# A change to a kernel

A Trainium2 kernel in raw Bass for eight cores. Each change is traced through the code before it is run; then its result is given, and at the end why.

## The inputs

From the reference program:

~~~python
kernel_name = 'mk_sandwich_d1_jaxref_1024_9f56c7'
def setup_inputs(seed: int = 0):
    np.random.seed(seed)
    _w = jnp.asarray
    def _L0_attn_setup():
        import jax, jax.numpy as jnp
        import numpy as np
        EPS = 1e-06
        def _phi(x):
            return jax.nn.elu(x) + 1.0
        key = jax.random.key(seed)
        k1, k2, k3, k4, k5 = jax.random.split(key, 5)
        B, S, H, Dh = (4, 4096, 16, 64)
        E = H * Dh
        query = jax.random.normal(k1, (B, S, E), dtype=jnp.float32)
        scale = 1.0 / np.sqrt(Dh)
        Wq = jax.random.normal(k2, (H, Dh, Dh), dtype=jnp.float32) * scale
        Wk = jax.random.normal(k3, (H, Dh, Dh), dtype=jnp.float32) * scale
        Wv = jax.random.normal(k4, (H, Dh, Dh), dtype=jnp.float32) * scale
        Wo = jax.random.normal(k5, (E, E), dtype=jnp.float32) * (1.0 / np.sqrt(E))
        return {'query': query, 'Wq': Wq, 'Wk': Wk, 'Wv': Wv, 'Wo': Wo}
    _L0_attn_in = _L0_attn_setup()
    def _L0_ffn_setup():
        import jax, jax.numpy as jnp
        import numpy as np
        D_MODEL = 1024
        key = jax.random.key(seed)
        k_x, k_w, k_a1, k_a2 = jax.random.split(key, 4)
        x = jax.random.normal(k_x, (4, 2048, D_MODEL), dtype=jnp.float32)
        weight = jax.random.normal(k_w, (D_MODEL, D_MODEL), dtype=jnp.float32) * 0.02
        aux_weight1 = jax.random.normal(k_a1, (D_MODEL, D_MODEL), dtype=jnp.float32) * 0.02
        aux_weight2 = jax.random.normal(k_a2, (D_MODEL, D_MODEL), dtype=jnp.float32) * 0.02
        bias = jnp.zeros((D_MODEL,), dtype=jnp.float32)
        return {'x': x, 'weight': weight, 'aux_weight1': aux_weight1, 'aux_weight2': aux_weight2, 'bias': bias}
    _L0_ffn_in = _L0_ffn_setup()
    _d = {
        "L0_attn_query": _L0_attn_in["query"],
        "L0_attn_Wq": _L0_attn_in["Wq"],
        "L0_attn_Wk": _L0_attn_in["Wk"],
        "L0_attn_Wv": _L0_attn_in["Wv"],
        "L0_attn_Wo": _L0_attn_in["Wo"],
        "L0_ffn_weight": _L0_ffn_in["weight"],
        "L0_ffn_aux_weight1": _L0_ffn_in["aux_weight1"],
        "L0_ffn_aux_weight2": _L0_ffn_in["aux_weight2"],
        "L0_ffn_bias": _L0_ffn_in["bias"],
    }
    _x0 = _d["L0_attn_query"]
    _d["L0_attn_query"] = jax.random.normal(jax.random.fold_in(jax.random.key(seed), 1), (16, 2048, 1024), dtype=_x0.dtype)
    del _x0
    return _d
~~~

## The kernel

This version passes the check below. Parts that the changes do not touch are left out, as marked.

~~~python
import numpy as np
import concourse.bass as bass
import concourse.mybir as mybir
from concourse.bass_utils import run_bass_kernel_spmd
from contextlib import ExitStack
F32 = mybir.dt.float32
BF16 = mybir.dt.bfloat16
AF = mybir.ActivationFunctionType
ALU = mybir.AluOpType
D = 1024
NCH = 8
NCORES = 8
SEQ_PER_CORE = 2
SEQLEN = 2048
NT = SEQLEN // 128
NG = SEQ_PER_CORE * NT
ROWS = SEQ_PER_CORE * SEQLEN
# ... lines 18 to 20 left out
B0 = 24
SLOTS = B0 + NG + 3
FIRST_Q = 8
FIRST_P = 16
NSTAGE = 2 * NCH
def k_tile(T):
    if 0 <= T < B0 + 4:
        return T
    return T - 2 if B0 + 6 <= T < B0 + 10 else None
def q_at(T):
    s = T - B0
# ... lines 32 to 36 left out
def den_at(T):
    s = T - B0
    if T == 17:
        return 0
    return s // 4 + 1 if s % 4 == 0 and 0 <= s <= 24 else None
def scale_at(T):
    s = T - B0
    if T in (21, 22):
        return 0, T - 21
    return (s // 4 + 1, s % 4 - 2) if 0 <= s < 28 and s % 4 >= 2 else None
def kv_at(T):
    s = T - B0
    if T < B0:
# ... lines 50 to 52 left out
def b_tile(T):
    return T - B0 if B0 <= T < B0 + NG else None
def b_tiles(T):
    s = T - B0
    if s == NG - 2:
        return [NG - 2, NG - 1]
    return [s] if 0 <= s < NG - 2 else []
def build_nc():
# ... lines 61 to 65 left out
    wo_d = nc.dram_tensor("wo", [D, D], F32, kind="ExternalInput").ap()
    wt_d = nc.dram_tensor("wt", [D, D], F32, kind="ExternalInput").ap()
# ... lines 68 to 71 left out
    y_d = nc.dram_tensor("y", [ROWS, D], F32, kind="ExternalOutput").ap()
    rden_d = nc.dram_tensor("rden_scratch", [NG // 4, 16, 512], BF16).ap()
    A = nc.alloc_sbuf_tensor
# ... lines 75 to 78 left out
    eye_b = A("eye_b", [128, 128], BF16)
# ... lines 80 to 90 left out
    x1_b = [late[:, i * D:(i + 1) * D] for i in range(5)]
    t_b = [late[:, (5 + i) * D:(6 + i) * D] for i in range(2)]
    xn2_b = [big_aq[:, (14 + i) * D:(15 + i) * D] for i in range(2)]
    xn2t_b = [A(f"xn2t_b{i}", [128, D], BF16) for i in range(2)]
    xa_b = [first.bitcast(F32)[:, i * D:(i + 1) * D] for i in range(3)]
    xn_b = [first[:, (6 + i) * D:(7 + i) * D] for i in range(2)] + [A("xn_b2", [128, D], BF16)[:]]
# ... lines 97 to 101 left out
    rdbc_b = A("rdbc_b", [128, NCH * 512], BF16)
    junk_b = A("junk_b", [128, D], BF16)
    bias_b = xb_b[(NSTAGE + 1) % 3]
# ... lines 105 to 114 left out
    nm1_s = A("nm1_s", [128, NG], F32)
    bn_s = [A(f"bn_s{i}", [128, 12], F32) for i in range(2)]
    ag_s = [A(f"ag_s{i}", [128, 2], F32) for i in range(2)]
    sw_s = [A(f"sw_s{i}", [128, 1], F32) for i in range(2)]
    nw_s = [A(f"nw_s{i}", [128, 1], F32) for i in range(2)]
    ve_s = A("ve_s", [128, 4], F32)
    r1_s = [A(f"r1_s{i}", [128, 1], F32) for i in range(2)]
    ss_s = [A(f"ss_s{i}", [128, 4], F32) for i in range(2)]
    r2_s = [A(f"r2_s{i}", [128, 1], F32) for i in range(2)]
    r3_s = [A(f"r3_s{i}", [128, 1], F32) for i in range(2)]
    mb3_s = [A(f"mb3_s{i}", [128, 1], F32) for i in range(2)]
    r4_s = [A(f"r4_s{i}", [128, 1], F32) for i in range(2)]
    mb4_s = [A(f"mb4_s{i}", [128, 1], F32) for i in range(2)]
    PS_K = nc.alloc_psum_tensor("PS_K", [128, D], F32)
    PS_G = nc.alloc_psum_tensor("PS_G", [128, D], F32)
# ... lines 130 to 143 stand in the diff
    def rows(g):
        return slice(g * 128, (g + 1) * 128)
    with ExitStack() as st:
        def sem(name):
            return st.enter_context(nc.semaphore(name))
        s_xa = [sem(f"xa_loaded{i}") for i in range(3)]
# ... lines 150 to 157 stand in the diff
        g_const = sem("pool_const")
        g_s = sem("pool_small")
        g_xn = sem("pool_xn")
        g_w = sem("pool_weight_centred")
        g_r2 = sem("pool_r2")
# ... lines 163 to 168 stand in the diff
        v_ag = sem("dve_ag")
        v_kf = sem("dve_kf")
        v_gz = sem("dve_gz")
# ... lines 172 to 181 stand in the diff
        a_rk = sem("act_relu_k")
        a_ex = sem("act_exp_k")
        a_rl = sem("act_relu_q")
        a_eq = sem("act_exp_q")
        a_gt = sem("act_gt")
        a_kvt = sem("act_kvt")
        a_kv = sem("act_kv_half")
        a_den = sem("act_den")
        a_s2 = sem("act_ss2")
        a_s3 = sem("act_ss3")
# ... lines 192 to 197 stand in the diff
        p_kvt = sem("pe_kvt")
        p_qp = sem("pe_q_piece")
        p_pp = sem("pe_p_piece")
        p_kv = sem("pe_kv_half")
        p_q = sem("pe_q")
        p_d = sem("pe_den")
        p_a = sem("pe_a")
        p_h = sem("pe_h")
        st.enter_context(nc.allow_low_precision(
            "deliberate bf16 matmul-operand casts; fp32 accumulation and elementwise math"))
        st.enter_context(nc.allow_non_contiguous_dma("broadcasts and small spreads"))
        block = st.enter_context(nc.Block())
        def xb_index(g):
            return NSTAGE + 2 + g
# ... lines 212 to 216 left out
        def _(e):
# ... lines 218 to 220 left out
            def stage(n):
                if n >= 3:
                    e.wait_ge(g_w, n - 2)
                elif n == 2:
                    e.wait_ge(v_w, 2)
                src, i = wt_d if n < NCH else wo_d, n + 1
                e.dma_start(out=xb_b[i % 3][:], in_=src[rows(n % NCH), :]).then_inc(s_xb[i % 3], 16)
            def load_bias():
                e.wait_ge(g_w, NSTAGE - 2)
                e.dma_start(out=bias_b[:], in_=bias_d.broadcast_to([128, D])
                            ).then_inc(s_xb[(NSTAGE + 1) % 3], 16)
            def load_b(g):
                n = xb_index(g)
                if g < 2:
                    e.wait_ge(g_w, NSTAGE - 1 + g)
                elif g == 2:
                    e.wait_ge(v_p, 2 * NCH)
# ... lines 238 to 257 stand in the diff
                    e.wait_ge(v_rd, b)
                e.dma_start(out=den_r[:], in_=den_s.rearrange("h (a b) -> h a b", b=64)
                            ).then_inc(s_den, 16)
            def keep(b):
# ... lines 262 to 270 stand in the diff
            for T in range(-1, SLOTS):
                s = T - B0
# ... lines 273 to 283 stand in the diff
                    load_bias()
                if T in (NSTAGE, NSTAGE + 1):
# ... lines 286 to 298 stand in the diff
        def _(e):
            n_small = [0]
            def small(inst):
                inst.then_inc(g_s, 1)
                n_small[0] += 1
            def settle():
                e.wait_ge(g_s, n_small[0])
            def load(name, dst, src):
                e.dma_start(out=dst, in_=src).then_inc(s_w[name], 16)
            def big(name, dst, src):
                load(name, dst.rearrange("p (c n) -> p c n", c=NCH),
                     src.rearrange("(c p) n -> p c n", p=128))
            def rstd(k, dst, var, scale):
                ve = ve_s[:, k:k + 1]
                small(e.tensor_scalar(ve, var, scale, float(EPS_LN), ALU.mult, ALU.add))
                settle()
                return e.tensor_tensor(dst, ve, pw_s[:], ALU.pow)
            def norm1(g):
# ... lines 317 to 319 left out
                small(e.tensor_scalar(nm1_s[:, g:g + 1], ag_s[j][:, 0:1], -1.0, 0.0,
                                      ALU.mult, ALU.add))
# ... lines 322 to 325 left out
                e.tensor_scalar(xn_b[g % 3], xa_b[g % 3], nm1_s[:, g:g + 1], r1_s[j][:],
                                ALU.add, ALU.mult).then_inc(g_xn, 1)
            def centre(n):
                j = n % 2
                e.wait_ge(a_sw, n + 1)
                small(e.tensor_scalar(nw_s[j][:], sw_s[j][:], -1.0 / D, 0.0, ALU.mult, ALU.add))
# ... lines 332 to 334 left out
                e.tensor_scalar(chunk(dst, n % NCH, D), xb_b[(n + 1) % 3][:], nw_s[j][:], 1.0,
                                ALU.add, ALU.mult).then_inc(g_w, 1)
            def rstd4(g):
                j = g % 2
                e.wait_ge(a_s4, g + 1)
                if g >= 2:
                    e.wait_ge(v_y, g - 1)
                rstd(3, r4_s[j][:], ss_s[j][:, 3:4], 1.0 / D ** 3).then_inc(g_r4, 1)
            def shift4(g):
                j = g % 2
                e.wait_ge(g_r4, g + 1)
                small(e.tensor_scalar(mb4_s[j][:], ss_s[j][:, 2:3], r4_s[j][:], -1.0 / D,
                                      ALU.mult, ALU.mult))
                settle()
                e.wait_ge(a_s3, g + 1)
# ... lines 350 to 355 stand in the diff
                if g >= 2:
                    e.wait_ge(v_x1, g - 1)
                if g:
                    e.wait_ge(g_r2, g)
                rstd(1, r2_s[j][:], ss_s[j][:, 0:1], 1.0 / D).then_inc(g_r2, 1)
            def norm3(g):
                j = g % 2
                e.wait_ge(a_s3, g + 1)
                small(rstd(2, r3_s[j][:], ss_s[j][:, 1:2], 1.0 / D))
                settle()
                small(e.tensor_scalar(mb3_s[j][:], nm1_s[:, g:g + 1], r3_s[j][:], float(ALPHA),
# ... lines 367 to 373 stand in the diff
            e.memset(ones_b[:], 1.0).then_inc(g_const, 1)
            big("a1", big_a1, a1_d)
            load("wq", wq_b[:], wq_d)
            load("wv", wv_b[:], wv_d)
            big("a2", a2_b, a2_d)
            e.wait_ge(g_const, 2)
            norm1(0)
            for T in range(SLOTS):
                s = T - B0
                if T < B0 and k_tile(T + 1) is not None:
# ... lines 384 to 394 stand in the diff
                for g in b_tiles(T)[:1]:
# ... lines 396 to 420 stand in the diff
                    i = mm(chunk(PS_K, c), xnt[:, c * SEQLEN + t * 128:c * SEQLEN + (t + 1) * 128],
                           chunk(wk_b, c), True, True)
                i.then_inc(p_k, 1)
                k_free[0] = (a_ex, g + 1)
            def gram(g):
                t = g % NT
                e.wait_ge(v_kf, g + 1)
                if g == NT:
                    e.wait_ge(v_gz, 1)
                for c in range(NCH):
                    for k in range(2):
                        hs = slice(c * 128 + 64 * k, c * 128 + 64 * (k + 1))
                        mm(PS_G[64 * k:64 * (k + 1), c * 64:(c + 1) * 64], kf_b[g % 2][:, hs],
                           xn_b[g % 3][:, hs], t == 0 and c == 0, t == NT - 1)
                for c in range(NCH):
                    i = mm(PS_G[:, 512 + c:513 + c], chunk(kf_b[g % 2], c), ones_b[:, 0:1],
                           t == 0 and c == 0, t == NT - 1)
                i.then_inc(p_g, 1)
# ... lines 439 to 445 stand in the diff
            def kv_t(seq):
                e.wait_ge(a_gt, seq + 1)
# ... lines 448 to 460 stand in the diff
                        e.wait_ge((a_kv, v_kv)[h], n)
                    mm(ps_kv[seq][:, h * 512:(h + 1) * 512], chunk(gt_b, c),
                       chunk(wo_b, c, D)[:, h * 512:(h + 1) * 512], True, True).then_inc(p_kv, 1)
            def q_half(i, h):
                if i == 0 and h == 0:
                    e.wait_ge(s_w["a1"], 16)
                    e.wait_ge(g_w, NCH)
                if i:
                    e.wait_ge(v_q, 2 * i - 1 + h)
                for k in range(NCH):
                    r = mm(PS_H[:, h * 512:(h + 1) * 512],
                           chunk(big_a1, k, D)[:, i * 128:(i + 1) * 128],
                           chunk(big_wt, k, D)[:, h * 512:(h + 1) * 512], k == 0, k == NCH - 1)
                r.then_inc(p_qp, 1)
            def p_half(i, h):
                if i == 0:
                    e.wait_ge(s_w["a2"], 16)
                    e.wait_ge(v_q, 2 * NCH)
                else:
                    e.wait_ge(v_p, 2 * i - 1 + h)
                for k in range(NCH):
                    r = mm(PS_H[:, h * 512:(h + 1) * 512],
                           chunk(q_b, k, D)[:, i * 128:(i + 1) * 128],
                           chunk(a2_b, k, D)[:, h * 512:(h + 1) * 512], k == 0, k == NCH - 1)
# ... lines 485 to 492 stand in the diff
                for c2 in range(2):
                    c = 2 * p + c2
                    r = mm(chunk(PS_K, c2, 512), chunk(wq_b, c),
                           xnt[:, c * SEQLEN + b * 512:c * SEQLEN + (b + 1) * 512], True, True)
                r.then_inc(p_q, 1)
                k_free[0] = (a_eq, i + 1)
            def den(b, s):
                e.wait_ge(v_qf, 4 * b + 4)
                e.wait_ge(v_gz, b // 4 + 1)
                if b == 0:
                    e.wait_ge(a_xt, NT)
                elif s < 3:
                    e.wait_ge(v_p, 2 * NCH)
                else:
                    e.wait_ge(a_t, s - 2)
                for c in range(NCH):
                    r = mm(ps_den(b), chunk(zblk_b, c, 16), chunk(qf_b[b % 3], c, 512),
                           c == 0, c == NCH - 1)
                r.then_inc(p_d, 1)
            def attend(g):
# ... lines 513 to 524 stand in the diff
                        r = mm(ps_att(g)[:, h * 512:(h + 1) * 512], qf_b[b % 3][:, lo:lo + 128],
# ... lines 526 to 534 stand in the diff
                        e.wait_ge(a_t, g - 1)
                    elif g == NG - 9:
# ... lines 537 to 544 stand in the diff
                           chunk(p_b, c, D)[:, h * 512:(h + 1) * 512], c == 0, c == NCH - 1)
                if h:
                    r.then_inc(p_h, 1)
            e.wait_ge(v_w, 2)
            for T in range(SLOTS):
# ... lines 550 to 558 stand in the diff
                if FIRST_Q <= T < FIRST_Q + NCH:
                    q_half(T - FIRST_Q, 0)
                if FIRST_P <= T < FIRST_P + NCH:
                    p_half(T - FIRST_P, 0)
                if T == 18 or s == 12:
# ... lines 564 to 581 stand in the diff
                    if k_tile(T) is not None:
                        k_feat(k_tile(T))
                    if last is not None:
                        gram(last)
                else:
                    if last is not None:
                        gram(last)
                    if k_tile(T) is not None:
                        k_feat(k_tile(T))
                if len(steps) > 1:
                    q_step(steps[1])
                if T == 17 or s == 11:
                    gram_t(seq)
                if T == 17:
                    den(0, s)
        @block.vector
        def _(e):
            def stats1(g):
                j = g % 2
                wait_xa(e, g)
                if g >= 2:
                    e.wait_ge(g_xn, g - 1)
                e.bn_stats(bn_s[j][:, 0:6], xa_b[g % 3][:, 0:512])
                e.bn_stats(bn_s[j][:, 6:12], xa_b[g % 3][:, 512:1024]).then_inc(v_bn, 1)
                e.wait_ge(v_bn, g + 1)
                e.bn_aggr(ag_s[j][:], bn_s[j][:]).then_inc(v_ag, 1)
            def kf(g):
                j = g % 2
                e.wait_ge(a_ex, g + 1)
# ... lines 611 to 616 stand in the diff
                dst = chunk(qf_b[i // 4 % 3], i % 4, D)
                e.scalar_tensor_tensor(dst, exq_b[i % 2][:], 1.0, dst, ALU.min, ALU.add
                                       ).then_inc(v_qf, 1)
            def gram_out(seq):
                e.wait_ge(p_g, (seq + 1) * NT)
                if seq:
                    e.wait_ge(p_gt, seq)
                    e.wait_ge(p_d, 4 * seq)
                for k in range(2):
                    e.tensor_copy(
                        bass.AP(gblk_b, 64 * k * 1025, [[1024, 64], [128, NCH], [1, 64]]),
                        bass.AP(PS_G, 64 * k * 1024, [[1024, 64], [64, NCH], [1, 64]]))
                    i = e.tensor_copy(bass.AP(zblk_b, 64 * k * 128 + k, [[128, 64], [18, NCH]]),
                                      bass.AP(PS_G, 64 * k * 1024 + 512, [[1024, 64], [1, NCH]]))
                i.then_inc(v_gz, 1)
            def q_out(i, h):
                hs = slice(h * 512, (h + 1) * 512)
                e.wait_ge(p_qp, 2 * i + h + 1)
                e.tensor_copy(chunk(q_b, i, D)[:, hs], PS_H[:, hs]).then_inc(v_q, 1)
            def p_out(i, h):
                hs = slice(h * 512, (h + 1) * 512)
                e.wait_ge(p_pp, 2 * i + h + 1)
                if i == 0:
                    wait_xb(e, NSTAGE + 1)
                e.scalar_tensor_tensor(chunk(p_b, i, D)[:, hs], bias_b[:, hs], 1.0 / (ALPHA * D),
                                       PS_H[:, hs], ALU.mult, ALU.add).then_inc(v_p, 1)
            def kv_out(seq, c):
                e.wait_ge(p_kv, 2 * (seq * NCH + c) + 2)
                e.tensor_copy(chunk(kv_b[seq], c, D)[:, 512:1024], ps_kv[seq][:, 512:1024]
                              ).then_inc(v_kv, 1)
            def recip(b):
                e.wait_ge(s_den, 16 * (b + 1))
                if b:
                    e.wait_ge(s_rden, 16 * b)
                e.reciprocal(rden_r[:], den_r[:]).then_inc(v_rd, 1)
            def scale_q(b, half):
                e.wait_ge(s_rdbc, 32 * (b + 1))
                e.wait_ge(p_d, b + 1)
                for p in (2 * half, 2 * half + 1):
                    e.tensor_tensor(chunk(qf_b[b % 3], p, D), chunk(qf_b[b % 3], p, D),
                                    chunk(rdbc_b, p, D), ALU.mult).then_inc(v_q2, 1)
            def resid(g):
                e.wait_ge(p_a, g + 1)
                wait_xb(e, xb_index(g))
                e.wait_ge(g_r2, g + 1)
                if g >= 5:
                    e.wait_ge(s_out[g % 5], 16 * (g // 5))
                e.scalar_tensor_tensor(x1_b[g % 5], ps_att(g)[:], r2_s[g % 2][:],
                                       xb_b[xb_index(g) % 3][:], ALU.mult, ALU.add
                                       ).then_inc(v_x1, 1)
            def finish(g):
                e.wait_ge(g_x1, g + 1)
# ... lines 669 to 674 stand in the diff
            e.wait_ge(s_w["eye"], 16)
            e.tensor_copy(eye_b[:], eye_f[:]).then_inc(v_w, 1)
            stats1(0)
            wait_xb(e, 0)
            e.tensor_copy(wk_b[:], xb_b[0][:]).then_inc(v_w, 1)
            e.wait_ge(v_const, 3)
            for T in range(SLOTS):
                s = T - B0
# ... lines 683 to 692 stand in the diff
                if FIRST_Q <= T < FIRST_Q + NCH:
                    q_out(T - FIRST_Q, 0)
                if FIRST_P <= T < FIRST_P + NCH:
                    p_out(T - FIRST_P, 0)
                if T < B0 and k_tile(T - 1) is not None:
                    kf(k_tile(T - 1))
                if kvs[0] is not None:
# ... lines 700 to 705 stand in the diff
                    q_out(T - FIRST_Q, 1)
                if FIRST_P <= T < FIRST_P + NCH:
# ... lines 708 to 720 stand in the diff
                if len(q_at(T)) > 1:
                    qf(q_at(T)[1])
        @block.scalar
        def _(e):
            def load_a(g):
# ... lines 726 to 740 stand in the diff
                    e.wait_ge(*last_junk[0])
                return junk_b[:]
# ... lines 743 to 750 stand in the diff
                if n >= 2:
                    e.wait_ge(g_w, n - 1)
                e.activation(junk(), xb_b[(n + 1) % 3][:], AF.Identity,
                             accum_out=sw_s[n % 2][:]).then_inc(a_sw, 1)
                last_junk[0] = (a_sw, n + 1)
            def phi_k(g):
                e.wait_ge(p_k, g + 1)
                if g >= 2:
                    e.wait_ge(p_g, g - 1)
                    e.wait_ge(v_kf, g - 1)
                e.activation(kf_b[g % 2][:], PS_K[:], AF.Relu).then_inc(a_rk, 1)
                e.activation(ex_b[g % 2][:], PS_K[:], AF.Exp).then_inc(a_ex, 1)
            def phi_q(i):
                b = i // 4
                e.wait_ge(p_q, i + 1)
                if b >= 3:
                    e.wait_ge(p_a, 4 * (b - 2))
                e.activation(chunk(qf_b[b % 3], i % 4, D), PS_K[:], AF.Relu).then_inc(a_rl, 1)
# ... lines 769 to 771 left out
            def gram_t_out(seq):
# ... lines 773 to 775 left out
                e.activation(gt_b[:], ps_gt[seq], AF.Copy).then_inc(a_gt, 1)
            def kv_t_out(seq):
                e.wait_ge(p_kvt, seq + 1)
                e.wait_ge(a_gt, seq + 1)
                e.activation(gt_b[:], ps_kv[seq][:], AF.Copy).then_inc(a_kvt, 1)
            def kv_out(seq, c):
                e.wait_ge(p_kv, 2 * (seq * NCH + c) + 1)
                if seq and c == 0:
                    e.wait_ge(p_g, NG)
                e.activation(chunk(kv_b[seq], c, D)[:, 0:512], ps_kv[seq][:, 0:512], AF.Copy
                             ).then_inc(a_kv, 1)
            def den_out(b):
# ... lines 788 to 790 left out
                e.activation(den_s[:], ps_den(b), AF.Identity, bias=epsa_s[0:16, :]
                             ).then_inc(a_den, 1)
            def tanh(g):
                j = g % 2
                e.wait_ge(p_h, g + 1)
                if g >= 2:
                    e.wait_ge(v_y, g - 1)
                e.activation(t_b[j], ps_ffn(g)[:], AF.Tanh, accum_out=ss_s[j][:, 2:3]).then_inc(a_t, 1)
            def square4(g):
                j = g % 2
                e.wait_ge(a_t, g + 1)
                if g >= 2:
                    e.wait_ge(g_r4, g - 1)
                e.activation(junk(), t_b[j], AF.Square, bias=ss_s[j][:, 2:3], scale=-float(D),
                             accum_out=ss_s[j][:, 3:4]).then_inc(a_s4, 1)
                last_junk[0] = (a_s4, g + 1)
            def square2(g):
# ... lines 808 to 811 left out
                e.activation(junk(), ps_att(g)[:], AF.Square, accum_out=ss_s[j][:, 0:1]
                             ).then_inc(a_s2, 1)
                last_junk[0] = (a_s2, g + 1)
            def square3(g):
                j = g % 2
                e.wait_ge(v_x1, g + 1)
                if g >= 2:
                    e.wait_ge(g_xn2, g - 1)
                e.activation(junk(), x1_b[g % 5], AF.Square, bias=nm1_s[:, g:g + 1],
                             accum_out=ss_s[j][:, 1:2]).then_inc(a_s3, 1)
                last_junk[0] = (a_s3, g + 1)
            for g in range(3):
                load_a(g)
            e.wait_ge(v_const, 3)
            e.activation(warm_s[:], epsa_s[:], AF.Exp)
            for T in range(SLOTS):
                s = T - B0
# ... lines 829 to 838 stand in the diff
                if b_tile(T - 3) is not None and k_tile(T - 1) is None:
                    square4(s - 3)
                for g in b_tiles(T)[:1]:
                    square2(g)
                if b_tile(T - 3) is not None and k_tile(T - 1) is not None:
                    square4(s - 3)
                if den_at(T) is not None and T >= B0:
                    den_out(den_at(T))
                if T == 18 or s == 12:
                    kv_t_out(seq)
                if kvs[0] is not None:
                    kv_out(seq, kvs[0])
                if q_at(T):
                    phi_q(q_at(T)[0])
                if T < NSTAGE:
                    weight_sums(T)
                if kvs[1] is not None:
                    kv_out(seq, kvs[1])
                for g in b_tiles(T)[:1]:
# ... lines 858 to 864 stand in the diff
                    phi_q(q_at(T)[1])
                if T == 17 or s == 11:
# ... lines 867 to 874 stand in the diff
    f32 = np.float32
    x = np.ascontiguousarray(np.asarray(L0_attn_query, dtype=f32))
    Wq = np.asarray(L0_attn_Wq, dtype=f32)
    Wk = np.asarray(L0_attn_Wk, dtype=f32)
    Wv = np.asarray(L0_attn_Wv, dtype=f32)
    wq = np.zeros((128, NCH, 128), dtype=f32)
    wk = np.zeros((128, NCH, 128), dtype=f32)
    wv = np.zeros((128, NCH, 128), dtype=f32)
    for c in range(NCH):
        for k in range(2):
            s = slice(64 * k, 64 * k + 64)
            wq[s, c, s] = Wq[2 * c + k]
            wk[s, c, s] = Wk[2 * c + k]
# ... lines 888 to 914 left out
~~~

## The check

Each version is built for the chip and then run in the instruction-level simulator with its race detector on. The run must end, and the outputs must be finite and agree with the reference within bounds. A version can fail by a data race, a semaphore race, a deadlock, NaN or inf, wrong values, a read of memory that it has not written, or a refusal by the build. The simulator fills memory that was never written with NaN and refuses most reads of bytes that still belong to an earlier tile.

## Change 1, to the kernel above

~~~diff
--- before.py
+++ after.py
@@ -130,14 +130,26 @@
     PS_A = nc.alloc_psum_tensor("PS_A", [128, D], F32)
     PS_H = nc.alloc_psum_tensor("PS_H", [128, D], F32)
     ps_t = [PS_A[:, i * 512:(i + 1) * 512].bitcast(BF16) for i in range(2)]
-    ps_gt = [ps_t[0], PS_G[:, 0:512].bitcast(BF16)]
+    ps_th = [PS_H[:, i * 512:(i + 1) * 512].bitcast(BF16) for i in range(2)]
+    ps_tg = PS_G[:, 0:512].bitcast(BF16)
+    ps_gt = [ps_t[0], ps_tg]
     ps_kv = [PS_A, PS_G]
     def ps_att(g):
         return PS_G if g > NT and g % 2 else PS_A
     def ps_ffn(g):
         return PS_K if g >= NG - 10 and g % 2 else PS_H
     def ps_den(b):
-        return (PS_A if b == 0 else PS_H)[0:16, 512:1024]
+        return PS_A[0:16, 512:1024] if b == 0 else PS_H[0:16, 0:512]
+    def ps_turn(g):
+        if g < NT:
+            return ps_t[g % 2]
+        if g < B0:
+            return ps_t[0]
+        return ps_th[1 if g in (B0, B0 + 6) else 0]
+    def ps_turn2(g):
+        if g < NT:
+            return ps_th[1]
+        return ps_tg if ps_att(g) is PS_G else ps_t[0]
     xnt3 = xnt.rearrange("p (c n) -> p c n", c=NCH)
     def chunk(buf, c, n=128):
         return buf[:, c * n:(c + 1) * n]
@@ -150,8 +162,7 @@
         s_xb = [sem(f"xb_loaded{i}") for i in range(3)]
         s_out = [sem(f"out_stored{i}") for i in range(5)]
         s_w = {n: sem(f"loaded_{n}") for n in ("eye", "wq", "wv", "a1", "a2")}
-        s_ta = [sem(f"xn_transposed{i}") for i in range(2)]
-        s_t2 = [sem(f"xn2_transposed{i}") for i in range(2)]
+        s_last = sem("last_half_stored")
         s_den = sem("den_spread")
         s_rden = sem("rden_stored")
         s_rdbc = sem("rden_broadcast")
@@ -163,6 +174,7 @@
         g_xn2 = sem("pool_xn2")
         g_r4 = sem("pool_r4")
         g_x1 = sem("pool_x1_shifted")
+        g_m4 = sem("pool_last_mean")
         v_const = sem("dve_const")
         v_w = sem("dve_eye_wk")
         v_bn = sem("dve_bn")
@@ -172,10 +184,13 @@
         v_q = sem("dve_q_piece")
         v_p = sem("dve_p_piece")
         v_kv = sem("dve_kv_half")
+        v_t2 = sem("dve_xn2t")
         v_qf = sem("dve_qf")
         v_rd = sem("dve_rden")
         v_q2 = sem("dve_qf_scaled")
         v_x1 = sem("dve_x1")
+        v_c4 = sem("dve_last_centred")
+        v_yh = sem("dve_last_half")
         v_y = sem("dve_y")
         a_xt = sem("act_xnt")
         a_sw = sem("act_weight_sums")
@@ -192,6 +207,7 @@
         a_t = sem("act_tanh")
         a_s4 = sem("act_ss4")
         p_t1 = sem("pe_t1")
+        p_t2 = sem("pe_t2")
         p_k = sem("pe_k")
         p_g = sem("pe_g")
         p_gt = sem("pe_gt")
@@ -238,20 +254,6 @@
                 else:
                     e.wait_ge(v_x1, g - 2)
                 e.dma_start(out=xb_b[n % 3][:], in_=x_d[rows(g), :]).then_inc(s_xb[n % 3], 16)
-            def turn_a(g):
-                t = g % NT
-                e.wait_ge(g_xn, g + 1)
-                e.wait_ge(p_q, t // 4 * 4 + 4)
-                e.wait_ge(p_k, t + 1 if t < 2 else g - 1)
-                e.dma_start_transpose(out=xnt3[:, :, t * 128:(t + 1) * 128], in_=xn_b[g % 3]
-                                      ).then_inc(s_ta[g % 2], 16)
-            def turn2(g):
-                j = g % 2
-                e.wait_ge(g_xn2, g + 1)
-                if g >= 2:
-                    e.wait_ge(p_h, g - 1)
-                e.dma_start_transpose(out=xn2t_b[j].rearrange("p (c n) -> p c n", c=NCH),
-                                      in_=xn2_b[j]).then_inc(s_t2[j], 16)
             def spread(b):
                 e.wait_ge(a_den, b + 1)
                 if b:
@@ -262,9 +264,25 @@
                 e.wait_ge(v_rd, b + 1)
                 e.dma_start(out=rden_d[b].rearrange("h (a b) -> (h a) b", b=64), in_=rden_r[:]
                             ).then_inc(s_rden, 16)
+            def broadcast(b):
+                e.wait_ge(s_rden, 16 * (b + 1))
+                if b:
+                    e.wait_ge(v_q2, 4 * b)
+                src = rden_d[b].rearrange("(c two) n -> two c n", two=2)
+                for k in range(2):
+                    e.dma_start(
+                        out=rdbc_b[64 * k:64 * (k + 1), :].rearrange("p (c n) -> p c n", c=NCH),
+                        in_=src[k:k + 1].broadcast_to([64, NCH, 512])).then_inc(s_rdbc, 16)
             def store(g):
                 e.wait_ge(v_y, g + 1)
                 e.dma_start(out=y_d[rows(g), :], in_=x1_b[g % 5]).then_inc(s_out[g % 5], 16)
+            def store_last():
+                g = NG - 1
+                e.wait_ge(v_yh, 1)
+                e.dma_start(out=y_d[rows(g), 0:512], in_=x1_b[g % 5][:, 0:512]).then_inc(s_last, 16)
+                e.wait_ge(v_y, g + 1)
+                e.dma_start(out=y_d[rows(g), 512:1024], in_=x1_b[g % 5][:, 512:1024]
+                            ).then_inc(s_out[g % 5], 16)
             load_first()
             for n in range(3):
                 stage(n)
@@ -273,11 +291,6 @@
                 b = den_at(T - 1)
                 if b is not None:
                     keep(b)
-                for g in b_tiles(T - 1):
-                    turn2(g)
-                u = k_tile(T + 1)
-                if u is not None and u >= NT:
-                    turn_a(u)
                 if 3 <= T + 3 < NSTAGE:
                     stage(T + 3)
                 if T == NSTAGE - 2:
@@ -286,13 +299,18 @@
                     load_b(T - NSTAGE)
                 if T == B0 - 1:
                     load_b(2)
+                if b is not None:
+                    broadcast(b)
                 b = den_at(T)
                 if b is not None:
                     spread(b)
                 if s >= 0 and s + 3 < NG:
                     load_b(s + 3)
-                if b_tile(T - 3) is not None:
+                if s - 3 == NG - 1:
+                    store_last()
+                elif b_tile(T - 3) is not None:
                     store(s - 3)
+            e.wait_ge(s_last, 16)
             for i in range(5):
                 e.wait_ge(s_out[i], 16 * ((NG - i + 4) // 5))
         @block.gpsimd
@@ -350,6 +368,11 @@
                 e.wait_ge(g_xn2, g + 1)
                 e.tensor_scalar(x1_b[g % 5], x1_b[g % 5], mb4_s[j][:], 1.0,
                                 ALU.add, ALU.mult).then_inc(g_x1, 1)
+            def mean4():
+                g = NG - 1
+                e.wait_ge(a_t, g + 1)
+                e.tensor_scalar(mb4_s[g % 2][:], ss_s[g % 2][:, 2:3], -1.0 / D, 0.0,
+                                ALU.mult, ALU.add).then_inc(g_m4, 1)
             def rstd2(g):
                 j = g % 2
                 e.wait_ge(a_s2, g + 1)
@@ -367,7 +390,7 @@
                                       ALU.mult, ALU.add))
                 settle()
                 if g >= 2:
-                    e.wait_ge(s_t2[j], 16 * (g // 2))
+                    e.wait_ge(p_t2, g - 1)
                 e.tensor_scalar(xn2_b[j], x1_b[g % 5], r3_s[j][:], mb3_s[j][:],
                                 ALU.mult, ALU.add).then_inc(g_xn2, 1)
             e.memset(pw_s[:], -0.5).then_inc(g_const, 1)
@@ -384,11 +407,15 @@
                     norm1(k_tile(T + 1))
                 if T < NSTAGE:
                     centre(T)
+                if s - 3 == NG - 1:
+                    mean4()
+                for g in b_tiles(T - 1)[1:]:
+                    norm3(g)
                 if b_tile(T - 3) is not None:
                     rstd4(s - 3)
                 for g in b_tiles(T)[:1]:
                     rstd2(g)
-                if b_tile(T - 3) is not None:
+                if b_tile(T - 3) is not None and s - 3 < NG - 1:
                     shift4(s - 3)
                 if T >= B0 and k_tile(T + 1) is not None:
                     norm1(k_tile(T + 1))
@@ -396,25 +423,50 @@
                     norm3(g)
                 for g in b_tiles(T)[1:]:
                     rstd2(g)
-                    norm3(g)
         @block.tensor
         def _(e):
             def mm(out, lhsT, rhs, start, stop):
                 return e.matmul(out, lhsT, rhs, start=start, stop=stop, skip_group_check=True)
             k_free = [None]
             def t1(g):
+                s = g - B0 if g < B0 + 4 else g + 2 - B0
                 e.wait_ge(g_xn, g + 1)
-                if g >= 2:
+                if g >= NT:
+                    e.wait_ge(a_xt, g)
+                elif g >= 2:
                     e.wait_ge(a_xt, g - 1)
+                if g == 18:
+                    e.wait_ge(a_gt, 1)
+                elif g == 19:
+                    e.wait_ge(a_kvt, 1)
+                elif 19 < g < B0:
+                    e.wait_ge(a_kv, 2 * (g - 19))
+                elif g >= B0:
+                    if s < 3:
+                        e.wait_ge(v_p, 2 * NCH)
+                    else:
+                        e.wait_ge(a_t, s - 2)
+                    if s == 1:
+                        e.wait_ge(a_den, 2)
+                    elif g == B0 + 6:
+                        e.wait_ge(v_t2, s - 1)
                 for c in range(NCH):
-                    i = e.transpose(chunk(ps_t[g % 2], c), chunk(xn_b[g % 3], c), eye_b[:])
+                    i = e.transpose(chunk(ps_turn(g), c), chunk(xn_b[g % 3], c), eye_b[:])
                 i.then_inc(p_t1, 1)
+            def t2(g):
+                e.wait_ge(g_xn2, g + 1)
+                if g in (0, 7):
+                    e.wait_ge(a_xt, B0 + g if g else B0 + 1)
+                if g < 2:
+                    e.wait_ge(v_p, 2 * NCH)
+                elif g < NT:
+                    e.wait_ge(a_t, g - 1)
+                for c in range(NCH):
+                    i = e.transpose(chunk(ps_turn2(g), c), chunk(xn2_b[g % 2], c), eye_b[:])
+                i.then_inc(p_t2, 1)
             def k_feat(g):
                 t = g % NT
-                if g < NT:
-                    e.wait_ge(a_xt, g + 1)
-                else:
-                    e.wait_ge(s_ta[g % 2], 16 * (t // 2 + 1))
+                e.wait_ge(a_xt, g + 1)
                 if g:
                     e.wait_ge(*k_free[0])
                 for c in range(NCH):
@@ -439,7 +491,7 @@
             def gram_t(seq):
                 e.wait_ge(v_gz, seq + 1)
                 if seq == 0:
-                    e.wait_ge(a_xt, NT)
+                    e.wait_ge(a_xt, NT + 2)
                 for c in range(NCH):
                     i = e.transpose(chunk(ps_gt[seq], c), chunk(gblk_b, c), eye_b[:])
                 i.then_inc(p_gt, 1)
@@ -448,13 +500,16 @@
                 if seq == 0:
                     e.wait_ge(s_w["wv"], 16)
                     e.wait_ge(a_den, 1)
+                    e.wait_ge(a_xt, NT + 3)
                 for c in range(NCH):
                     i = mm(chunk(ps_kv[seq], c), chunk(wv_b, c), chunk(gt_b, c), True, True)
                 i.then_inc(p_kvt, 1)
             def kv_piece(seq, c):
                 e.wait_ge(a_kvt, seq + 1)
-                if seq == 0 and c == 0:
-                    e.wait_ge(g_w, NSTAGE)
+                if seq == 0:
+                    e.wait_ge(a_xt, NT + 4 + c // 2)
+                    if c == 0:
+                        e.wait_ge(g_w, NSTAGE)
                 n = seq * NCH + c
                 for h in range(2):
                     if n:
@@ -485,8 +540,7 @@
                 r.then_inc(p_pp, 1)
             def q_step(i):
                 b, p = i % NT // 4, i % 4
-                if i < NT:
-                    e.wait_ge(a_xt, 4 * b + 4)
+                e.wait_ge(a_xt, i // 4 * 4 + 4)
                 if i == 0:
                     e.wait_ge(s_w["wq"], 16)
                 e.wait_ge(*k_free[0])
@@ -513,12 +567,15 @@
                 b, seq, t = g // 4, g // NT, g % NT
                 e.wait_ge(v_q2, 4 * b + 4)
                 if t == 0:
+                    e.wait_ge(a_xt, (B0, NG)[seq])
                     e.wait_ge(a_kv, NCH * (seq + 1))
                     e.wait_ge(v_kv, NCH * (seq + 1))
                 if g > NT + 1:
                     e.wait_ge(v_x1, g - 1)
                 elif g:
                     e.wait_ge(v_x1, g)
+                if g > NT + 1:
+                    e.wait_ge(v_t2, g - 1)
                 for h in range(2):
                     for c in range(NCH):
                         lo = c * 512 + t % 4 * 128
@@ -526,9 +583,13 @@
                                chunk(kv_b[seq], c, D)[:, h * 512:(h + 1) * 512],
                                c == 0, c == NCH - 1)
                 r.then_inc(p_a, 1)
-            def ffn_half(g, h, b):
+            def ffn_half(g, h, b, u):
                 if h == 0:
-                    e.wait_ge(s_t2[g % 2], 16 * (g // 2 + 1))
+                    e.wait_ge(v_t2, g + 1)
+                    if u is not None and u != B0 + 6:
+                        e.wait_ge(a_xt, u + 1)
+                    if b is not None:
+                        e.wait_ge(a_den, b + 1)
                     if g == 0:
                         e.wait_ge(v_p, 2 * NCH)
                     elif g > NG - 9:
@@ -537,8 +598,8 @@
                         e.wait_ge(a_eq, NG)
                     else:
                         e.wait_ge(a_t, g)
-                elif b is not None:
-                    e.wait_ge(a_den, b + 1)
+                elif g + 1 < NT:
+                    e.wait_ge(v_t2, g + 2)
                 ps = ps_ffn(g)
                 for c in range(NCH):
                     r = mm(ps[:, h * 512:(h + 1) * 512], chunk(xn2t_b[g % 2], c),
@@ -550,9 +611,9 @@
                 s = T - B0
                 last, b, steps = k_tile(T - 1), den_at(T), q_at(T)
                 seq, kvs = kv_at(T)
-                if T < NT:
+                if T < B0:
                     t1(T)
-                for g in b_tiles(T):
+                for g in b_tiles(T)[:1]:
                     attend(g)
                 if b is not None and T >= B0:
                     den(b, s)
@@ -564,18 +625,26 @@
                     kv_t(seq)
                 if kvs[0] is not None:
                     kv_piece(seq, kvs[0])
+                if T >= B0 and k_tile(T) is not None:
+                    t1(k_tile(T))
                 if steps:
                     q_step(steps[0])
+                if b_tile(T - 1) is not None and s - 1 < NT:
+                    t2(s - 1)
                 if FIRST_Q <= T < FIRST_Q + NCH:
                     q_half(T - FIRST_Q, 1)
                 if FIRST_P <= T < FIRST_P + NCH:
                     p_half(T - FIRST_P, 1)
                 if b_tile(T - 2) is not None:
-                    ffn_half(s - 2, 0, b)
+                    ffn_half(s - 2, 0, b, k_tile(T))
                 if kvs[1] is not None:
                     kv_piece(seq, kvs[1])
+                if b_tile(T - 1) is not None and s - 1 >= NT:
+                    t2(s - 1)
                 if b_tile(T - 2) is not None:
-                    ffn_half(s - 2, 1, b)
+                    ffn_half(s - 2, 1, b, k_tile(T))
+                for g in b_tiles(T)[1:]:
+                    attend(g)
                 if kvs[2] is not None:
                     kv_piece(seq, kvs[2])
                 if T < B0:
@@ -611,6 +680,11 @@
                 e.wait_ge(a_rk, g + 1)
                 e.scalar_tensor_tensor(kf_b[j][:], ex_b[j][:], 1.0, kf_b[j][:], ALU.min, ALU.add
                                        ).then_inc(v_kf, 1)
+            def xn2t(g):
+                e.wait_ge(p_t2, g + 1)
+                if g >= 2:
+                    e.wait_ge(p_h, g - 1)
+                e.tensor_copy(xn2t_b[g % 2][:], ps_turn2(g)).then_inc(v_t2, 1)
             def qf(i):
                 e.wait_ge(a_eq, i + 1)
                 e.wait_ge(a_rl, i + 1)
@@ -669,6 +743,21 @@
                 e.wait_ge(g_r4, g + 1)
                 e.scalar_tensor_tensor(x1_b[g % 5], t_b[g % 2], r4_s[g % 2][:], x1_b[g % 5],
                                        ALU.mult, ALU.add).then_inc(v_y, 1)
+            def finish_last():
+                g = NG - 1
+                spare = (g + 1) % 5
+                e.wait_ge(g_m4, 1)
+                e.wait_ge(s_out[spare], 16 * ((g - 4) // 5 + 1))
+                e.tensor_scalar(x1_b[spare], t_b[g % 2], mb4_s[g % 2][:], 1.0, ALU.add, ALU.mult
+                                ).then_inc(v_c4, 1)
+                e.wait_ge(v_c4, 1)
+                e.wait_ge(g_r4, g + 1)
+                e.wait_ge(g_xn2, g + 1)
+                for h in range(2):
+                    hs = slice(h * 512, (h + 1) * 512)
+                    i = e.scalar_tensor_tensor(x1_b[g % 5][:, hs], x1_b[spare][:, hs], r4_s[g % 2][:],
+                                               x1_b[g % 5][:, hs], ALU.mult, ALU.add)
+                    i.then_inc((v_yh, v_y)[h], 1)
             e.memset(gblk_b[:], 0.0).then_inc(v_const, 1)
             e.memset(zblk_b[:], 0.0).then_inc(v_const, 1)
             e.memset(epsa_s[:], float(EPS_ATTN)).then_inc(v_const, 1)
@@ -683,10 +772,10 @@
                 seq, kvs = kv_at(T)
                 if T == 17 or s == 11:
                     gram_out(seq)
+                if k_tile(T + 1) is not None:
+                    stats1(k_tile(T + 1))
                 if T >= B0 and k_tile(T - 1) is not None:
                     kf(k_tile(T - 1))
-                if k_tile(T + 1) is not None:
-                    stats1(k_tile(T + 1))
                 b = den_at(T - 1)
                 if b is not None:
                     recip(b)
@@ -700,6 +789,8 @@
                     kv_out(seq, kvs[0])
                 if scale_at(T) is not None and scale_at(T)[1]:
                     scale_q(*scale_at(T))
+                if b_tile(T - 1) is not None and s - 1 < NT:
+                    xn2t(s - 1)
                 for g in b_tiles(T)[:1]:
                     resid(g)
                 if FIRST_Q <= T < FIRST_Q + NCH:
@@ -708,13 +799,17 @@
                     p_out(T - FIRST_P, 1)
                 if q_at(T):
                     qf(q_at(T)[0])
+                if b_tile(T - 1) is not None and s - 1 >= NT:
+                    xn2t(s - 1)
                 if kvs[1] is not None:
                     kv_out(seq, kvs[1])
                 if scale_at(T) is not None and not scale_at(T)[1]:
                     scale_q(*scale_at(T))
                 if kvs[2] is not None:
                     kv_out(seq, kvs[2])
-                if b_tile(T - 3) is not None:
+                if s - 3 == NG - 1:
+                    finish_last()
+                if b_tile(T - 3) is not None and s - 3 < NG - 1:
                     finish(s - 3)
                 for g in b_tiles(T)[1:]:
                     resid(g)
@@ -726,15 +821,6 @@
                 if g >= 3:
                     e.wait_ge(g_xn, g - 2)
                 e.dma_start(out=xa_b[g % 3], in_=x_d[rows(g), :]).then_inc(s_xa[g % 3], 16)
-            def broadcast(b):
-                e.wait_ge(s_rden, 16 * (b + 1))
-                if b:
-                    e.wait_ge(v_q2, 4 * b)
-                src = rden_d[b].rearrange("(c two) n -> two c n", two=2)
-                for k in range(2):
-                    e.dma_start(
-                        out=rdbc_b[64 * k:64 * (k + 1), :].rearrange("p (c n) -> p c n", c=NCH),
-                        in_=src[k:k + 1].broadcast_to([64, NCH, 512])).then_inc(s_rdbc, 16)
             last_junk = [None]
             def junk():
                 if last_junk[0]:
@@ -743,8 +829,11 @@
             def cache(g):
                 t = g % NT
                 e.wait_ge(p_t1, g + 1)
+                if g >= NT:
+                    e.wait_ge(p_q, t // 4 * 4 + 4)
+                    e.wait_ge(p_k, t + 1)
                 e.activation(xnt3[:, :, t * 128:(t + 1) * 128],
-                             ps_t[g % 2].rearrange("p (c n) -> p c n", c=NCH),
+                             ps_turn(g).rearrange("p (c n) -> p c n", c=NCH),
                              AF.Copy).then_inc(a_xt, 1)
             def weight_sums(n):
                 wait_xb(e, n + 1)
@@ -829,10 +918,12 @@
                 seq, kvs = kv_at(T)
                 if b_tile(T - 3) is not None:
                     tanh(s - 3)
+                for g in b_tiles(T - 1)[1:]:
+                    square3(g)
                 if k_tile(T - 1) is not None:
                     phi_k(k_tile(T - 1))
-                if T < NT:
-                    cache(T)
+                if k_tile(T) is not None:
+                    cache(k_tile(T))
                 u = k_tile(T)
                 if u is not None and u + 3 < NG:
                     load_a(u + 3)
@@ -858,7 +949,6 @@
                     square3(g)
                 for g in b_tiles(T)[1:]:
                     square2(g)
-                    square3(g)
                 if kvs[2] is not None:
                     kv_out(seq, kvs[2])
                 if len(q_at(T)) > 1:
@@ -867,8 +957,6 @@
                     gram_t_out(seq)
                 if T == 17:
                     den_out(0)
-                if den_at(T - 1) is not None:
-                    broadcast(den_at(T - 1))
     return nc
 def kernel(L0_attn_query, L0_attn_Wq, L0_attn_Wk, L0_attn_Wv, L0_attn_Wo,
            L0_ffn_weight, L0_ffn_aux_weight1, L0_ffn_aux_weight2, L0_ffn_bias):
~~~

### Trace

1. Hunks in order.
- PSUM views: `ps_th` (PS_H bank halves as bf16), `ps_tg` (PS_G bank 0), `ps_den` for b≥1 moved to PS_H bank 0, `ps_turn` and `ps_turn2` added.
- Semaphores: `s_ta` and `s_t2` go; `s_last`, `g_m4`, `v_t2`, `v_c4`, `v_yh`, `p_t2` come.
- SP: `turn_a` and `turn2` removed, `broadcast` moved in from ACT, `store_last` added.
- Pool: `mean4` added; `norm3(31)` moved to slot s=31; xn2 reuse waits `p_t2`.
- PE: `t1` for all 32 tiles, new `t2`, new waits in `gram_t`, `kv_t`, `kv_piece`, `q_step`, `attend`, `ffn_half`; `attend(31)` moved to the end of its slot.
- DVE: `xn2t`, `finish_last`, `stats1` before `kf`.
- ACT: `cache` for all tiles; `square3(31)` moved.

2. Constants: B0=24, NT=16, NG=32, SLOTS=59, so the last s is 34. `k_tile` gives 24..27 at s=0..3 and 28..31 at s=6..9, which matches `s = g - B0 if g < B0 + 4 else g + 2 - B0`.

3. PS_A bank 0 for tiles 16..23. `t1(16)` waits `a_xt` 16, `t1(17)` waits 17, and `gram_t(0)` waits 18, so cache(17) has read. `t1(18)` waits `a_gt` 1; `kv_t(0)` waits `a_xt` 19 and `a_den` 1, covering both banks. `t1(19)` waits `a_kvt` 1. `t1(20)` waits `a_kv` 2, and pieces c=2,3 wait `a_xt` 21; `t1(23)` waits `a_kv` 8. Bank 1 is untouched by these tiles. `attend(0)` waits `a_xt` 24. The alternation holds.

4. Does `cache` deadlock on `p_q >= t//4*4+4`? At T=24 it needs q steps 0..11. The first q step of a slot waits at most for phi_k(T-1) or an earlier phi_q, and both precede cache(T) on ACT. The old `k_feat(T)` already needed those steps through `turn_a`, after the slot's first q step. One place is tighter: `kv_piece(0,2)` waits `a_xt` 21, and `kvs[0]` stands before `q_step(steps[0])`. If step 7 first ran in slot 20, that would cycle. The body of `q_at` and the piece slots are left out, so this cannot be settled from print.

5. PS_H, first trips.
- s=0: den(1) in bank 0, `t1(24)` in bank 1, both after `v_p` 16.
- s=1: `t1(25)` in bank 0 waits `a_den` 2; `t2(0)` in bank 1 waits `a_xt` 25, so cache(24) has read it.
- s=2: `t1(26)` waits `a_xt` 26. `t2(1)` rewrites bank 1 with no direct `v_t2` wait. Its `g_xn2` 2 descends from a_s3, then v_x1 2, and on the in-order DVE queue resid(1) follows xn2t(0) in slot 1. The completion chain closes it.
- `ffn_half(0,0)` waits `a_xt` 27 for bank 0; half 1 waits `v_t2` 2 for bank 1.

6. PS_H, middle and end. At s=3, `t1(27)` and `t2(2)` wait `a_t` 1, so tanh(0) has left both banks. At s=4, den(2) waits `a_t` 2 and ffn(2) half 0 waits `a_den` 3. At s=8, den(3) is in bank 0 and `t1(30)` in bank 1: it waits `a_t` 6 and `v_t2` 7; `t2(7)` then waits `a_xt` 31 and half 1 of ffn(6) waits `v_t2` 8. At s=9, `t1(31)` in bank 0 waits `a_t` 7, and tanh(6) follows ffn(6), which waited for den(3). At s=16, `t2(15)` waits `a_t` 14. At s=24, den(7) waits `a_t` 22 and ffn(22) waits `a_den` 8.

7. Second-sequence `t2` in PS_A and PS_G. `t2(16)` uses PS_A bank 0 after norm3(16), hence after square2 and resid have read it. `attend(18)` waits `v_t2` 17, i.e. xn2t(16). `attend(17)` goes to PS_G after the seq-1 kv drains, by `a_kv` 16 and `v_kv` 16 at g=16. `attend(31)` waits `v_t2` 30; xn2t(29) precedes resid(31) on DVE and t2(29) precedes it on PE. No circle.

8. Accumulation bits. The Trainium skill's PSUM page says a 2-byte transpose clears its bank's bits and overwrites. The long group is the gram in PS_G over T=16..34; `ps_tg` is first used by `gram_t(1)`, after p_g 32. Groups in PS_A and PS_H finish within their half, and no transpose enters the same bank in between. Even, unit-step 128-element chunks place every element correctly.

9. `xn2t(g)` waits `p_h` g-1, so ffn(g-2) has read the buffer; ffn(g) waits `v_t2` g+1. Its chunk layout equals the old transposed layout. DVE copies bf16 from PSUM to SBUF, which is legal. `xn2_b` reuse waits `p_t2` g-1. In slot s, xn2t(s-1) precedes resid(s) for s≤16, and its PE producer needs only earlier norm3 work; no cycle appears.

10. `broadcast` on SP at den slot +1: `keep(b)` precedes it, `s_rden` 16(b+1) orders the DRAM read, and `v_q2` 4b guards `rdbc_b`. For b=1 at T=25, scale_q(0) ran at T=21 and 22. The scale at s=2 comes after, and load_b for later tiles is not needed before then. SP holds the value of `b` from `den_at(T-1)` until the call. Sound.

11. Tail. norm3(31) at s=31 waits a_s3 32; ACT issues square3(31) after tanh(28), fed by slot 30. `mean4` rewrites mb4_s[1] last read by shift4(29): `a_t` 32 needs tanh(31), which waits `v_y` 30, which needs g_x1 30. `finish_last` uses x1_b[2]; `s_out[2]` must reach 96, and tiles 2,7,12,17,22,27 give six stores. `v_c4` orders the read back; g_xn2 32 protects x1_b[1]. (t − mean)·r4 + x1 equals the old sum. s_out[1] counts 1,6,…,26 and the second half of 31: 112, as awaited; `s_last` covers the other half.

12. `stats1` before `kf`: stats1(g) waits `g_xn` g-1, from norm1(g-2) in an earlier Pool slot; no dependency on the kf now behind it. The `q_step` wait `a_xt` i//4*4+4 replaces order formerly inherited from `s_ta`: step 31 needs cache(31) at T=33. `attend(16)` waiting `a_xt` 32 comes at s=16, after s=9.

13. Weighing: no printed line leaves an unordered access. The riskiest new access is `t2(1)` rewriting PS_H bank 1 after xn2t(0), closed by `e.wait_ge(g_xn2, g + 1)` through resid. The residual doubt is a hang from the unseen `q_at` placement in step 4. The forecast is a pass.

Verdict before the run: it passes the check (chance of passing: 83 in 100).

### Result

The version passed the check. It also gave the right result on a Trainium2 chip.

## Why change 1 passed

A near version deadlocked:

~~~text
DeadlockException: Deadlock detected!
simulate(): machine quiescent with 5 timeline(s) still parked — deadlock:
  Core 0: ACT waits for PE, PE waits for ACT.
  Core 0: ACT is stuck at I-6563 (EventSemaphore, just before kernel.py:835): pe_t1 (Sem160) is 30 and must be >= 31. PE I-3653 (Matmult, kernel.py:454) would add 1, but comes 8 instructions after I-3645, where PE is stuck; 1 more instruction would add to it.
  Core 0: PE is stuck at I-3645 (EventSemaphore, just before kernel.py:454): act_den (Sem155) is 3 and must be >= 4. ACT I-6577 (Activation, kernel.py:880) would add 1, but comes 14 instructions after I-6563, where ACT is stuck; 4 more instructions would add to it.
[cut]
~~~

From that version to this one:

~~~diff
--- before.py
+++ after.py
@@ -146,5 +146,5 @@
         if g < B0:
             return ps_t[0]
-        return ps_th[1 if g == B0 else 0]
+        return ps_th[1 if g in (B0, B0 + 6) else 0]
     def ps_turn2(g):
         if g < NT:
@@ -449,6 +449,6 @@
                     if s == 1:
                         e.wait_ge(a_den, 2)
-                    elif s and s % 4 == 0:
-                        e.wait_ge(a_den, s // 4 + 2)
+                    elif g == B0 + 6:
+                        e.wait_ge(v_t2, s - 1)
                 for c in range(NCH):
                     i = e.transpose(chunk(ps_turn(g), c), chunk(xn_b[g % 3], c), eye_b[:])
@@ -456,6 +456,6 @@
             def t2(g):
                 e.wait_ge(g_xn2, g + 1)
-                if g == 0:
-                    e.wait_ge(a_xt, B0 + 1)
+                if g in (0, 7):
+                    e.wait_ge(a_xt, B0 + g if g else B0 + 1)
                 if g < 2:
                     e.wait_ge(v_p, 2 * NCH)
@@ -587,5 +587,5 @@
                 if h == 0:
                     e.wait_ge(v_t2, g + 1)
-                    if u is not None:
+                    if u is not None and u != B0 + 6:
                         e.wait_ge(a_xt, u + 1)
                     if b is not None:
~~~

The fragile place is slot s=8, where den(3) and the transpose of tile 30 both run. In the near version `ps_turn(30)` was `ps_th[0]`, the PS_H bank of den(3), so `t1(30)` waited `a_den` 8 // 4 + 2 = 4. ACT issues `cache(30)` before `den_out(3)`, and `cache(30)` waits `p_t1` 31.

The message names both halves: ACT stuck with pe_t1 30 of 31, PE stuck with act_den 3 of 4. The missing increment, I-6577, lies 14 instructions behind I-6563 on ACT. The deciding rule comes from the code and the message: an in-order queue cannot reach an increment queued behind its own wait.

Here `ps_th[1 if g in (B0, B0 + 6) else 0]` gives tile 30 the other bank, so the `a_den` wait goes. `e.wait_ge(v_t2, s - 1)` asks for 7, so `xn2t(6)` has read that bank; `a_t` 6 means tanh(5) has drained it. `t2(7)` then waits `a_xt` 31, the copy by `cache(30)`, and half 1 of `ffn_half` for tile 6 waits `v_t2` 8. Half 0 shares its bank with den(3) and still waits `a_den` 4. ACT reaches tanh(5) before `cache(30)`, `t2(6)` and `xn2t(6)` stand in slot s=7, and `t1(30)` stands before `t2(7)` on PE, so these waits close no cycle.

The trace in hindsight. Step 6 decided it for the banks: it recounted `a_t` 6, `v_t2` 7, `a_xt` 31 and `v_t2` 8 at s=8. It did not test whether PE's waits for `t1(30)` lie behind `cache(30)` on ACT, which is where the near version hung; step 13 ranked `t2(1)` riskiest instead.

Step 4 is false in "waits at most for phi_k(T-1) or an earlier phi_q": `q_step` also waits `a_xt` i//4*4+4, and step 0 waits `s_w["wq"]`. Step 8 is false in "T=16..34": the second gram begins with tile 16 at T=17. Step 9 is false in "needs only earlier norm3 work": `t2` also waits `a_xt` for tiles 0 and 7, `v_p` for tiles 0 and 1, and `a_t` for tiles 2 to 15.

Step 4 left the `q_at` and piece slots open because their lines are left out; the pass settles that no hang arises there.

To carry over. When PSUM work moves to another engine's copy-out, check for each slot where two results share a bank that the wait protecting the bank is not met by an increment queued behind that same copy-out.
